# A change to a kernel

A Trainium2 kernel in raw Bass. Each change is traced through the code before it is run; then its result is given, and at the end why.

## The kernel

This version passes the check below. Parts that the changes do not touch are left out, as marked.

~~~python
from contextlib import ExitStack
import concourse.bass as bass
from concourse import mybir
ALU = mybir.AluOpType
ACT = mybir.ActivationFunctionType
AX = mybir.AxisListType
F32 = mybir.dt.float32
F16 = mybir.dt.float16
BF16 = mybir.dt.bfloat16
I32 = mybir.dt.int32
I16 = mybir.dt.int16
P = 128
VOCAB = 25000
EPS = 1e-5
H_SHIFT = 10
# ... lines 16 to 22 stand in the diff
    E = ctx_t.shape[0]
    K = D // P
    TILES = T // P
    JOBS = TILES + E - 1
    C = ids.shape[1]
    PER = VOCAB // E
    assert ids.shape == (P, C) and P * C == T and D * 4 == 2048
    with ExitStack() as stack:
        def sb(name, shape, dt):
            return stack.enter_context(nc.sbuf_tensor(name, shape, dt))
        def psum(name, shape, dt):
            return stack.enter_context(nc.psum_tensor(name, shape, dt))
        def sem(name):
            return stack.enter_context(nc.semaphore(name))
        ident = sb("ident", [P, P], F32)
        ident_bf = sb("ident_bf", [P, P], BF16)
# ... lines 39 to 45 stand in the diff
        iota_job = sb("iota_job", [P, JOBS], F32)
        iota_slot = sb("iota_slot", [P, JOBS], F32)
        minus_half = sb("minus_half", [P, 1], F32)
        ids_s = sb("ids_s", [P, C], I32)
# ... lines 50 to 68 left out
        job_e = sb("job_e", [P, JOBS], F32)
        job_slot = sb("job_slot", [P, JOBS], F32)
        slot_e = sb("slot_e", [P, JOBS], F32)
        mask = sb("mask", [P, JOBS], F32)
        job_expert_i = sb("job_expert_i", [1, JOBS], I32)
# ... lines 74 to 96 stand in the diff
        x1 = sb("x1", [P, TILES * D], F32)
        w32 = sb("w32", [P, E * K * D], F32)
        h2 = w32
        w_hi = sb("w_hi", [P, E * K * D], F16)
        w_lo = sb("w_lo", [P, E * K * D], F16)
        hT_hi = sb("hT_hi", [P, TILES * D], F16)
        hT_lo = sb("hT_lo", [P, TILES * D], F16)
        h = sb("h", [P, D], F32)
        sg = sb("sg", [P, D], F32)
        z = sb("z", [P, D], F32)
        zT_hi = sb("zT_hi", [P, D], F16)
        zT_lo = sb("zT_lo", [P, D], F16)
        bn1 = sb("bn1", [P, 6], F32)
# ... lines 110 to 139 stand in the diff
        ids_loaded, g_loaded, wf_loaded = sem("ids_loaded"), sem("g_loaded"), sem("wf_loaded")
        w_loaded = [sem(f"w_loaded{e}") for e in range(E)]
        x_gathered = [sem(f"x_gathered{i}") for i in range(TILES)]
        stored = sem("stored")
        pool_const, pool_fill = sem("pool_const"), sem("pool_fill")
        route = sem("route")
        sums_done, sort_done = sem("sums_done"), sem("sort_done")
# ... lines 147 to 154 stand in the diff
        h_done, hT_done = sem("h_done"), sem("hT_done")
        hT_hi_done, hT_lo_done = sem("hT_hi_done"), sem("hT_lo_done")
        a_done, silu_done, z_done, zT_done = sem("a_done"), sem("silu_done"), sem("z_done"), sem("zT_done")
        zT_hi_done, zT_lo_done, y_done, x1_done = sem("zT_hi_done"), sem("zT_lo_done"), sem("y_done"), sem("x1_done")
# ... lines 159 to 180 stand in the diff
                         wf_t.rearrange("(k p) f -> p k f", p=P)).then_inc(wf_loaded, 16)
        @block.gpsimd
        def _(pool):
# ... lines 184 to 187 left out
            pool.memset(ident[:, :], 0.0).then_inc(pool_fill, 1)
# ... lines 189 to 196 left out
            pool.iota(iota_q[:, :], [[1, P]], base=0, channel_multiplier=0,
                      allow_small_or_imprecise_dtypes=True).then_inc(pool_const, 1)
            pool.iota(token_no[:, :], [[1, C]], base=0, channel_multiplier=C,
                      allow_small_or_imprecise_dtypes=True).then_inc(pool_const, 1)
            pool.iota(iota_tile[:, :, :], [[0, C], [1, TILES]], base=0, channel_multiplier=0,
                      allow_small_or_imprecise_dtypes=True).then_inc(pool_const, 1)
            pool.iota(iota_job[:, :], [[1, JOBS]], base=0, channel_multiplier=0,
                      allow_small_or_imprecise_dtypes=True).then_inc(pool_const, 1)
            pool.iota(iota_slot[:, :], [[P, JOBS]], base=0, channel_multiplier=1,
                      allow_small_or_imprecise_dtypes=True).then_inc(pool_const, 1)
# ... lines 207 to 214 stand in the diff
                                        bass.IndirectOffsetOnAxis(ap=token_of[:, i:i + 1], axis=0),
                                        bounds_check=T - 1).then_inc(x_gathered[i], 16)
            def rstd_first(i):
# ... lines 218 to 264 stand in the diff
        def _(pe):
            pe.wait_ge(pool_const, 2)
# ... lines 267 to 270 left out
            for c in range(C):
                if c % 4 == 0:
# ... lines 273 to 313 stand in the diff
                    mm = pe.transpose(zT_ps[:, k * P:(k + 1) * P], z[:, k * P:(k + 1) * P], ident[:, :])
                mm.then_inc(zT_done, 1)
            def expert_of(j):
                return pe.value_load(job_expert_i[0:1, bass.ds(j, 1)], min_val=0, max_val=E - 1)
            def tile_of(j):
                return pe.value_load(job_tile_i[0:1, bass.ds(j, 1)], min_val=0, max_val=TILES - 1)
            def job(j):
                tile, expert = tile_of(j), expert_of(j)
# ... lines 322 to 327 stand in the diff
            transpose_h(0)
            pe.wait_ge(jobs_ready, 2)
            for j in range(E):
                job(j)
            with pe.Fori(E, TILES - 1) as j:
# ... lines 333 to 364 stand in the diff
        def _(act):
            act.dma_start(g_s[:, 0:1], g_x.partition_broadcast(P)).then_inc(g_loaded, 16)
            act.dma_start(g_s[:, 1:2], g_f.partition_broadcast(P)).then_inc(g_loaded, 16)
            act.wait_ge(g_loaded, 32)
            act.activation(tg[:, :], g_s[:, :], ACT.Tanh).then_inc(tanh_done, 1)
# ... lines 370 to 432 stand in the diff
            def routed(ins):
                step[0] += 1
                ins.then_inc(route, 1)
                dve.wait_ge(route, step[0])
# ... lines 437 to 455 left out
            dve.wait_ge(pool_const, 5)
            routed(dve.tensor_tensor(hit[:, :, :], iota_tile[:, :, :],
                                     tile_f[:, :].unsqueeze(2).to_broadcast([P, C, TILES]), ALU.is_equal))
            dve.tensor_tensor(pick[:, :, :], hit[:, :, :], token_no[:, :].unsqueeze(2).to_broadcast([P, C, TILES]),
                              ALU.mult)
            for c in range(C):
                dve.tensor_scalar(onehot[:, c, :], iota_q[:, :], q_f[:, c:c + 1], None, ALU.is_equal)\
# ... lines 463 to 468 stand in the diff
            routed(dve.tensor_scalar(start_i[:, :], start_i[:, :], P.bit_length() - 1, None, ALU.logical_shift_right))
            for e in range(1, E):
                ins = dve.tensor_scalar(bound[:, e:e + 1], start_i[:, e:e + 1], float(TILES - 1), float(e),
                                        ALU.min, ALU.add)
            routed(ins)
            dve.wait_ge(pool_const, 7)
            routed(dve.tensor_scalar(job_e[:, :], iota_job[:, :], bound[:, 1:2], None, ALU.is_ge))
            for e in range(2, E):
                routed(dve.scalar_tensor_tensor(out=job_e[:, :], in0=iota_job[:, :], scalar=bound[:, e:e + 1],
# ... lines 478 to 483 stand in the diff
            for e in range(2, E):
# ... lines 485 to 544 stand in the diff
                    .then_inc(hT_lo_done, 1)
            def z_of(j):
# ... lines 547 to 554 stand in the diff
            def add_y(j):
                tile = dve.value_load(job_tile_i[0:1, bass.ds(j, 1)], min_val=0, max_val=TILES - 1)
                dve.wait_ge(y_done, j + 1)
                if not isinstance(j, int) or j > 0:
                    dve.wait_ge(x1_done, j)
                dve.scalar_tensor_tensor(out=block_of(x1, tile), in0=y_ps[:, :], scalar=job_mul[:, bass.ds(j, 1)],
                                         in1=block_of(x1, tile), op0=ALU.mult, op1=ALU.add).then_inc(x1_done, 1)
# ... lines 562 to 666 stand in the diff
    from concourse import mybir as _mybir
    from concourse.bass_utils import run_bass_kernel_spmd as _run
    nc = _bacc.Bacc("TRN2", target_bir_lowering=False, num_devices=1)
    a = {k: _np.asarray(v) for k, v in inputs.items()}
    B, S, D = a["x"].shape
# ... lines 672 to 685 left out
~~~

## The check

Each version is built for the chip and then run in the instruction-level simulator with its race detector on. The run must end, and the outputs must be finite and agree with the reference within bounds. A version can fail by a data race, a semaphore race, a deadlock, NaN or inf, wrong values, a read of memory that it has not written, or a refusal by the build. The simulator fills memory that was never written with NaN and refuses most reads of bytes that still belong to an earlier tile.

## Change 1, to the kernel above

~~~diff
--- before.py
+++ after.py
@@ -16,7 +16,8 @@
 EXP_MASK = 0x7F800000
 ONE = 1 << 23
 BIAS = 127
-W_EXP = 38
+ROW_MIN, ROW_MAX = 34, 104
+NB = 4
 E4M3_MAX = 448.0
 def gated_experts_kernel(nc, x, ids, ctx_t, g_x, g_f, wf_t, out):
     T, D = x.shape
@@ -39,7 +40,10 @@
         below = sb("below", [P, P], F16)
         above = sb("above", [P, P], F16)
         ones_h = sb("ones_h", [P, P], F16)
-        ones_r = sb("ones_r", [2, P], F32)
+        ones_bf = sb("ones_bf", [P, P], BF16)
+        ones_f = sb("ones_f", [P, P], F32)
+        scale_coef = sb("scale_coef", [P, 4], F32)
+        scale_off = sb("scale_off", [P, 4], F32)
         iota_q = sb("iota_q", [P, P], F16)
         iota_tile = sb("iota_tile", [P, C, TILES], F32)
         token_no = sb("token_no", [P, C], F32)
@@ -74,23 +78,21 @@
         job_tile_i = sb("job_tile_i", [1, JOBS], I32)
         g_s = sb("g_s", [P, 2], F32)
         tg = sb("tg", [P, 2], F32)
-        wmax_e = sb("wmax_e", [P, E], F32)
-        wmax = sb("wmax", [P, 2], F32)
-        wmax_g = sb("wmax_g", [2, 1], F32)
-        wmax_d = sb("wmax_d", [2, 2], F32)
-        wmax_b = sb("wmax_b", [P, 2], F32)
-        wexp = sb("wexp", [P, 1], I32)
-        s_w = sb("s_w", [P, 1], I32)
-        inv_a = sb("inv_a", [P, 1], I32)
-        z_mul = sb("z_mul", [P, 1], I32)
-        inv_y = sb("inv_y", [P, 1], I32)
-        y_mul = sb("y_mul", [P, 1], F32)
+        row_sq = sb("row_sq", [P, E], F32)
+        half_i = sb("half_i", [P, E], I32)
+        half_f = sb("half_f", [P, E], F32)
+        w_bits = sb("w_bits", [P, E, 4], I32)
+        job_is = sb("job_is", [P, E, JOBS], F32)
+        job_of = sb("job_of", [P, E, JOBS], F32)
+        job_inv_a = sb("job_inv_a", [P, JOBS], F32)
+        job_z_mul = sb("job_z_mul", [P, JOBS], F32)
         job_mul = sb("job_mul", [P, JOBS], F32)
+        diag = sb("diag", [P, P], F32)
+        wf_max = sb("wf_max", [P, 2], F32)
         wf_scale = sb("wf_scale", [P, 1], F32)
         wf_inv = sb("wf_inv", [P, 1], F32)
         rmax = sb("rmax", [P, TILES], F32)
-        xmax = sb("xmax", [P, 1], F32)
-        xmax_g = sb("xmax_g", [1, 1], F32)
+        xmax = sb("xmax", [P, 2], F32)
         x_scale = sb("x_scale", [P, 1], F32)
         x_inv = sb("x_inv", [P, 1], F32)
         out_scale = sb("out_scale", [P, 1], F32)
@@ -110,30 +112,36 @@
         mv1 = sb("mv1", [P, 2], F32)
         var1 = sb("var1", [P, 1], F32)
         rstd1 = sb("rstd1", [P, 1], F32)
+        nmr1 = sb("nmr1", [P, 1], F32)
         bn2 = sb("bn2", [P, 6], F32)
         mv2 = sb("mv2", [P, 2], F32)
         var2 = sb("var2", [P, 1], F32)
         rstd2 = sb("rstd2", [P, 1], F32)
+        nmr2 = sb("nmr2", [P, 1], F32)
         wf = sb("wf", [P, K * D], BF16)
         wf_v = sb("wf_v", [P, K * D], F32)
         wf_e = sb("wf_e", [P, K * D], BF16)
         wf_m = sb("wf_m", [P, K * D], BF16)
         wf_q = sb("wf_q", [P, K * D], BF16)
-        v = sb("v", [P, 2, D], F32)
-        ve = sb("ve", [P, 2, D], BF16)
-        vm = sb("vm", [P, 2, D], BF16)
-        vt = sb("vt", [P, 2, D], F32)
-        q8 = sb("q8", [P, 2, D], BF16)
-        qT = sb("qT", [P, 2, D], BF16)
-        y8 = sb("y8", [P, 2, D], BF16)
+        v_vt = w_hi[:, :].bitcast(F32)
+        v = v_vt[:, 0:NB * D].rearrange("p (b d) -> p b d", b=NB)
+        vt = v_vt[:, NB * D:2 * NB * D].rearrange("p (b d) -> p b d", b=NB)
+        ve = sb("ve", [P, NB, D], BF16)
+        vm = sb("vm", [P, NB, D], BF16)
+        q8 = sb("q8", [P, NB, D], BF16)
+        qT = sb("qT", [P, NB, D], BF16)
+        y8 = sb("y8", [P, NB, D], BF16)
         a_ps = psum("a_ps", [P, D], F32)
         y_ps = psum("y_ps", [P, D], F32)
         hT_ps = psum("hT_ps", [P, D], F32)
         zT_ps = psum("zT_ps", [P, D], F32)
         r_ps = psum("r_ps", [P, 512], F32)
         c_ps = psum("c_ps", [P, 512], F32)
-        qT_ps = [psum(f"qT_ps{i}", [P, 2 * D], BF16) for i in range(2)]
-        f_ps = [a_ps, y_ps]
+        n_ps = psum("n_ps", [P, 512], F32)
+        m_ps = psum("m_ps", [P, 512], F32)
+        f_ps = [a_ps, y_ps, hT_ps, zT_ps]
+        qT_ps = [n_ps[:, :].bitcast(BF16), r_ps[:, :].bitcast(BF16), c_ps[:, :].bitcast(BF16)]
+        NQ = len(qT_ps)
         base_ps = r_ps[:, 0:E]
         start_ps = c_ps[:, 64:64 + E + 1]
         sort_ps = c_ps[:, 0:TILES]
@@ -147,8 +155,10 @@
         onehot_done = sem("onehot_done")
         tokens_ready, jobs_ready = sem("tokens_ready"), sem("jobs_ready")
         tanh_done = sem("tanh_done")
-        wm_step, wmax_T, wmax_B = sem("wm_step"), sem("wmax_T"), sem("wmax_B")
-        w_scales = sem("w_scales")
+        squares_done, norms_done, norms_read = sem("squares_done"), sem("norms_done"), sem("norms_read")
+        w_scales, job_scales = sem("w_scales"), sem("job_scales")
+        wf_step, wf_max_done, wf_scaled = sem("wf_step"), sem("wf_max_done"), sem("wf_scaled")
+        nmr1_done, nmr2_done = sem("nmr1_done"), sem("nmr2_done")
         w_hi_done, w_lo_done = sem("w_hi_done"), sem("w_lo_done")
         bn1_done, mv1_done, var1_done, rstd1_done = sem("bn1_done"), sem("mv1_done"), sem("var1_done"), sem("rstd1_done")
         bn2_done, mv2_done, var2_done, rstd2_done = sem("bn2_done"), sem("mv2_done"), sem("var2_done"), sem("rstd2_done")
@@ -159,22 +169,35 @@
         h2_done, rmax_done = sem("h2_done"), sem("rmax_done")
         wfv_done, wfe_done, wfm_done, wft_done, wfq_done = (sem("wfv_done"), sem("wfe_done"), sem("wfm_done"),
                                                             sem("wft_done"), sem("wfq_done"))
-        xm_step, xmax_T, xmax_B = sem("xm_step"), sem("xmax_T"), sem("xmax_B")
-        v_done, ve_done, vm_done, vt_done, q8_done = (sem("v_done"), sem("ve_done"), sem("vm_done"), sem("vt_done"),
-                                                      sem("q8_done"))
+        xm_step, xmax_done = sem("xm_step"), sem("xmax_done")
+        v_done, ve_done, vm_done, vt_done = sem("v_done"), sem("ve_done"), sem("vm_done"), sem("vt_done")
+        q8_done = [sem(f"q8_done{i}") for i in range(TILES)]
         qT_done, qT_copied, f_done, y8_done, out_done = (sem("qT_done"), sem("qT_copied"), sem("f_done"),
                                                          sem("y8_done"), sem("out_done"))
+        M_OFF = 64 - BIAS
+        SCALES = [(-1, BIAS + 15 - M_OFF),
+                  (1, BIAS - 15 - H_SHIFT + M_OFF),
+                  (-1, BIAS - 15 - H_SHIFT + 5 - M_OFF),
+                  (3, BIAS - 15 - 5 + 3 * M_OFF)]
+        S_W, INV_A, Z_MUL, INV_Y = range(4)
+        def w_scale(e, n):
+            return w_bits[:, e, n:n + 1].bitcast(F32)
         def chunk(t, i, k):
             return t[:, bass.ds(i * D + k * P, P)]
         def block_of(t, i):
             return t[:, bass.ds(i * D, D)]
         def w_block(t, e, k):
             return t[:, bass.ds(e * (K * D) + k * D, D)]
+        STORE_LAG = 4
+        def on_pool(i):
+            return i % 4 != 3
         block = stack.enter_context(nc.Block())
         @block.sync
         def _(sp):
             sp.dma_start(ids_s[:, :], ids).then_inc(ids_loaded, 16)
             for e in range(E):
+                if e == 2:
+                    sp.wait_ge(x_gathered[1], 16)
                 sp.dma_start(w32[:, e * K * D:(e + 1) * K * D].rearrange("p (k f) -> p k f", k=K),
                              ctx_t[e].rearrange("(k p) f -> p k f", p=P)).then_inc(w_loaded[e], 16)
             sp.dma_start(wf[:, :].rearrange("p (k f) -> p k f", k=K),
@@ -207,8 +230,13 @@
             pool.affine_select(out=ident[:, :], in_=ident[:, :], compare_op=ALU.not_equal, fill=1.0, base=0,
                                pattern=[[-1, P]], channel_multiplier=1).then_inc(pool_const, 1)
             pool.memset(minus_half[:, :], -0.5).then_inc(pool_const, 1)
-            pool.memset(ones_r[:, :], 1.0).then_inc(pool_const, 1)
-            pool.wait_ge(pool_const, 10)
+            pool.memset(ones_bf[:, :], 1.0).then_inc(pool_const, 1)
+            for n, (coef, off) in enumerate(SCALES):
+                pool.memset(scale_coef[:, n:n + 1], float(coef))
+                ins = pool.memset(scale_off[:, n:n + 1], float(off * ONE))
+            ins.then_inc(pool_const, 1)
+            pool.memset(ones_f[:, :], 1.0).then_inc(pool_const, 1)
+            pool.wait_ge(pool_const, 12)
             pool.tensor_copy(ident_bf[:, :], ident[:, :]).then_inc(pool_const, 1)
             def gather(i):
                 pool.indirect_dma_start(block_of(x1, i), None, x,
@@ -218,47 +246,56 @@
                 pool.wait_ge(var1_done, i + 1)
                 if not isinstance(i, int) or i > 0:
                     pool.wait_ge(h_done, i)
+                    pool.wait_ge(nmr1_done, i)
                 pool.tensor_tensor(rstd1[:, :], var1[:, :], minus_half[:, :], ALU.pow)\
                     .then_inc(rstd1_done, 1)
             def rstd_second(i):
                 pool.wait_ge(var2_done, i + 1)
                 if not isinstance(i, int) or i > 0:
                     pool.wait_ge(h2_done, i)
+                    pool.wait_ge(nmr2_done, i)
                 pool.tensor_tensor(rstd2[:, :], var2[:, :], minus_half[:, :], ALU.pow)\
                     .then_inc(rstd2_done, 1)
             def store_tile(i):
                 pool.wait_ge(out_done, i + 1)
                 pool.indirect_dma_start(out, bass.IndirectOffsetOnAxis(ap=token_of[:, i:i + 1], axis=0),
                                         block_of(x1, i), None, bounds_check=T - 1).then_inc(stored, 16)
+            def job(j):
+                if not isinstance(j, int) or j + 2 < TILES:
+                    rstd_first(j + 2)
+                if not isinstance(j, int) or j >= E:
+                    rstd_second(j - E)
             pool.wait_ge(tokens_ready, 1)
-            after_gather = {3: 0, 5: 1, 9: 2, 13: 3}
+            after_gather = {4: 0, 7: 1, 13: 2}
             for i in range(TILES):
                 gather(i)
                 if i in after_gather:
                     rstd_first(after_gather[i])
-            rstd_first(4)
-            pool.wait_ge(wfm_done, 1)
-            for k in range(K):
-                cols = slice(k * D, (k + 1) * D)
-                pool.tensor_tensor(wf_v[:, cols], wf_v[:, cols], wf_m[:, cols], ALU.add).then_inc(wft_done, 1)
-                pool.wait_ge(wft_done, k + 1)
-                pool.tensor_tensor(wf_q[:, cols], wf_v[:, cols], wf_m[:, cols], ALU.subtract).then_inc(wfq_done, 1)
-                if k % 2 == 1:
-                    rstd_first(5 + k // 2)
-            with pool.Fori(E + 3, TILES) as i:
-                rstd_first(i)
-                rstd_second(i - E - 3)
-            for i in range(TILES - E - 3, TILES):
-                rstd_second(i)
+            for j in range(1, E + 1):
+                job(j)
+            with pool.Fori(E + 1, TILES - 2) as j:
+                job(j)
+            for j in range(TILES - 2, TILES + E):
+                job(j)
+                if j == JOBS - 2:
+                    pool.wait_ge(wfm_done, 1)
+                if JOBS - 2 <= j < JOBS:
+                    for k in range((j - JOBS + 2) * K // 2, (j - JOBS + 3) * K // 2):
+                        cols = slice(k * D, (k + 1) * D)
+                        pool.tensor_tensor(wf_v[:, cols], wf_v[:, cols], wf_m[:, cols], ALU.add).then_inc(wft_done, 1)
+                        pool.wait_ge(wft_done, k + 1)
+                        pool.tensor_tensor(wf_q[:, cols], wf_v[:, cols], wf_m[:, cols], ALU.subtract)\
+                            .then_inc(wfq_done, 1)
             for i in range(TILES):
-                pool.wait_ge(vt_done, i + 1)
-                if i >= 2:
-                    pool.wait_ge(qT_done, i - 1)
-                pool.tensor_tensor(q8[:, i % 2, :], vt[:, i % 2, :], vm[:, i % 2, :], ALU.subtract)\
-                    .then_inc(q8_done, 1)
-                if i >= 3:
-                    store_tile(i - 3)
-            for i in range(TILES - 3, TILES):
+                if on_pool(i):
+                    pool.wait_ge(vt_done, i + 1)
+                    if i >= NB:
+                        pool.wait_ge(qT_done, i - NB + 1)
+                    pool.tensor_tensor(q8[:, i % NB, :], vt[:, i % NB, :], vm[:, i % NB, :], ALU.subtract)\
+                        .then_inc(q8_done[i], 1)
+                if i >= STORE_LAG:
+                    store_tile(i - STORE_LAG)
+            for i in range(TILES - STORE_LAG, TILES):
                 store_tile(i)
             pool.wait_ge(stored, 16 * TILES)
         @block.tensor
@@ -273,41 +310,51 @@
                     pe.wait_ge(onehot_done, c + 4)
                 mm = pe.matmul(sort_ps, onehot[:, c, :], pick[:, c, :], start=(c == 0), stop=(c == C - 1))
             mm.then_inc(sort_done, 1)
-            pe.wait_ge(pool_const, 10)
-            pe.wait_ge(wm_step, E + 2)
-            pe.transpose(hT_ps[0:2, 0:P], wmax[:, :], ident[:, :]).then_inc(wmax_T, 1)
-            pe.wait_ge(wm_step, E + 4)
-            pe.matmul(hT_ps[:, P:P + 2], ones_r[:, :], wmax_d[:, :], start=True, stop=True).then_inc(wmax_B, 1)
+            def row_norms(e):
+                if e == 0:
+                    pe.wait_ge(pool_const, 10)
+                else:
+                    pe.wait_ge(norms_read, e)
+                for k in range(K):
+                    pe.wait_ge(squares_done, K * e + k + 1)
+                    mm = pe.matmul(n_ps[:, :], ones_bf[:, :], w_block(w_lo, e, k).bitcast(BF16), start=(k == 0),
+                                   stop=(k == K - 1))
+                mm.then_inc(norms_done, 1)
+            row_norms(0)
+            row_norms(1)
             def transpose_h(i):
                 pe.wait_ge(h_done, i + 1)
-                if isinstance(i, int) and i == 0:
-                    pe.wait_ge(wm_step, E + 5)
                 for k in range(K):
                     mm = pe.transpose(hT_ps[:, k * P:(k + 1) * P], h[:, k * P:(k + 1) * P], ident[:, :])
                 mm.then_inc(hT_done, 1)
-            def product(ps, lhs_hi, lhs_lo, expert):
-                for k in range(K):
+            def product(ps, lhs_hi, lhs_lo, expert, lo_ready, first=None):
+                for k in range(K):
+                    if first is not None:
+                        pe.wait_ge(w_hi_done, K * first + k + 1)
                     pe.matmul(ps, lhs_hi(k), w_block(w_hi, expert, k), start=(k == 0), stop=False)
+                for k in range(K):
+                    if first is not None:
+                        pe.wait_ge(w_lo_done, K * first + k + 1)
                     pe.matmul(ps, lhs_hi(k), w_block(w_lo, expert, k), start=False, stop=False)
+                lo_ready()
                 for k in range(K):
                     mm = pe.matmul(ps, lhs_lo(k), w_block(w_hi, expert, k), start=False, stop=(k == K - 1))
                 return mm
             def up(j, tile, expert):
-                if not isinstance(j, int) or j < TILES:
+                loading = not isinstance(j, int) or j < TILES
+                if loading:
                     pe.wait_ge(hT_hi_done, j + 1)
-                    pe.wait_ge(hT_lo_done, j + 1)
-                if isinstance(j, int) and j < E:
-                    pe.wait_ge(w_hi_done, j + 1)
-                    pe.wait_ge(w_lo_done, j + 1)
-                product(a_ps[:, :], lambda k: chunk(hT_hi, tile, k), lambda k: chunk(hT_lo, tile, k), expert)\
-                    .then_inc(a_done, 1)
+                def lo_ready():
+                    if loading:
+                        pe.wait_ge(hT_lo_done, j + 1)
+                product(a_ps[:, :], lambda k: chunk(hT_hi, tile, k), lambda k: chunk(hT_lo, tile, k), expert,
+                        lo_ready, j if isinstance(j, int) and j < E else None).then_inc(a_done, 1)
             def down(j, expert):
                 pe.wait_ge(zT_hi_done, j + 1)
-                pe.wait_ge(zT_lo_done, j + 1)
                 if not isinstance(j, int) or j > 0:
                     pe.wait_ge(x1_done, j)
                 product(y_ps[:, :], lambda k: zT_hi[:, k * P:(k + 1) * P], lambda k: zT_lo[:, k * P:(k + 1) * P],
-                        expert).then_inc(y_done, 1)
+                        expert, lambda: pe.wait_ge(zT_lo_done, j + 1)).then_inc(y_done, 1)
             def transpose_z(j):
                 pe.wait_ge(z_done, j + 1)
                 for k in range(K):
@@ -322,6 +369,8 @@
                 up(j, tile, expert)
                 if not isinstance(j, int) or j + 1 < TILES:
                     transpose_h(j + 1)
+                if isinstance(j, int) and 2 <= j + 1 < E:
+                    row_norms(j + 1)
                 if not isinstance(j, int) or j > 0:
                     down(j - 1, expert_of(j - 1))
                 transpose_z(j)
@@ -333,32 +382,32 @@
                 job(j)
             for j in range(TILES - 1, JOBS):
                 job(j)
+                if j == TILES - 1:
+                    pe.wait_ge(pool_const, 12)
+                    pe.wait_ge(wf_step, 2)
+                    pe.matmul(m_ps[:, 0:P], ones_f[:, :], diag[:, :], start=True, stop=True).then_inc(wf_max_done, 1)
             down(JOBS - 1, expert_of(JOBS - 1))
-            pe.wait_ge(xm_step, 1)
-            pe.transpose(r_ps[0:1, 0:P], xmax[:, :], ident[:, :]).then_inc(xmax_T, 1)
             pe.wait_ge(xm_step, 2)
-            pe.matmul(r_ps[:, P:P + 1], ones_r[0:1, :], xmax_g[:, :], start=True, stop=True).then_inc(xmax_B, 1)
+            pe.matmul(m_ps[:, P:2 * P], ones_f[:, :], diag[:, :], start=True, stop=True).then_inc(xmax_done, 1)
             def transpose_q(i):
-                pe.wait_ge(q8_done, i + 1)
-                if i >= 2:
-                    pe.wait_ge(qT_copied, i - 1)
-                for k in range(K):
-                    mm = pe.transpose(qT_ps[i % 2][:, k * P:(k + 1) * P], q8[:, i % 2, k * P:(k + 1) * P],
+                pe.wait_ge(q8_done[i], 1)
+                if i >= NQ:
+                    pe.wait_ge(qT_copied, i - NQ + 1)
+                for k in range(K):
+                    mm = pe.transpose(qT_ps[i % NQ][:, k * P:(k + 1) * P], q8[:, i % NB, k * P:(k + 1) * P],
                                       ident_bf[:, :])
                 mm.then_inc(qT_done, 1)
-            pe.wait_ge(pool_const, 11)
+            pe.wait_ge(pool_const, 13)
             pe.wait_ge(wfq_done, K)
             transpose_q(0)
             for i in range(TILES):
                 if i + 1 < TILES:
                     transpose_q(i + 1)
                 pe.wait_ge(qT_copied, i + 1)
-                if i >= 2:
-                    pe.wait_ge(y8_done, i - 1)
-                else:
-                    pe.wait_ge(x1_done, JOBS)
-                for k in range(K):
-                    mm = pe.matmul(f_ps[i % 2][:, :], qT[:, i % 2, k * P:(k + 1) * P], wf_q[:, k * D:(k + 1) * D],
+                if i >= NB:
+                    pe.wait_ge(y8_done, i - NB + 1)
+                for k in range(K):
+                    mm = pe.matmul(f_ps[i % NB][:, :], qT[:, i % NB, k * P:(k + 1) * P], wf_q[:, k * D:(k + 1) * D],
                                    start=(k == 0), stop=(k == K - 1))
                 mm.then_inc(f_done, 1)
         @block.scalar
@@ -370,63 +419,98 @@
             def hT_high(i):
                 act.wait_ge(hT_done, i + 1)
                 act.activation(block_of(hT_hi, i), hT_ps[:, :], ACT.Copy).then_inc(hT_hi_done, 1)
+            def squares(e):
+                act.wait_ge(w_loaded[e], 16)
+                for k in range(K):
+                    act.activation(w_block(w_lo, e, k).bitcast(BF16), w_block(w32, e, k), ACT.Square)\
+                        .then_inc(squares_done, 1)
             def w_high(e):
-                cols = slice(e * K * D, (e + 1) * K * D)
-                act.activation(w_hi[:, cols], w32[:, cols], ACT.Copy, scale=s_w[:, :].bitcast(F32))\
-                    .then_inc(w_hi_done, 1)
+                act.wait_ge(w_scales, e + 1)
+                for k in range(K):
+                    act.activation(w_block(w_hi, e, k), w_block(w32, e, k), ACT.Copy, scale=w_scale(e, S_W))\
+                        .then_inc(w_hi_done, 1)
+            def norm_first(i):
+                act.wait_ge(nmr1_done, i + 1)
+                if not isinstance(i, int) or i > 0:
+                    act.wait_ge(hT_done, i)
+                act.activation(h[:, :], block_of(x1, i), ACT.Identity, bias=nmr1[:, :], scale=rstd1[:, :])\
+                    .then_inc(h_done, 1)
+            def norm_second(i):
+                act.wait_ge(nmr2_done, i + 1)
+                act.activation(block_of(h2, i), block_of(x1, i), ACT.Identity, bias=nmr2[:, :], scale=rstd2[:, :])\
+                    .then_inc(h2_done, 1)
             def silu(j):
                 act.wait_ge(a_done, j + 1)
+                if isinstance(j, int) and j < E:
+                    act.wait_ge(job_scales, 3 * (j + 1))
                 if not isinstance(j, int) or j > 0:
                     act.wait_ge(z_done, j)
-                act.activation(sg[:, :], a_ps[:, :], ACT.Silu, scale=inv_a[:, :].bitcast(F32)).then_inc(silu_done, 1)
+                act.activation(sg[:, :], a_ps[:, :], ACT.Silu, scale=job_inv_a[:, bass.ds(j, 1)]).then_inc(silu_done, 1)
             def zT_high(j):
                 act.wait_ge(zT_done, j + 1)
                 if not isinstance(j, int) or j > 0:
                     act.wait_ge(y_done, j)
                 act.activation(zT_hi[:, :], zT_ps[:, :], ACT.Copy).then_inc(zT_hi_done, 1)
             def job(j):
-                silu(j)
-                if not isinstance(j, int) or j + 1 < TILES:
+                fixed = isinstance(j, int)
+                if not fixed or j < JOBS:
+                    silu(j)
+                if not fixed or j + 1 < TILES:
                     hT_high(j + 1)
-                zT_high(j)
-            act.wait_ge(w_scales, 4)
+                if not fixed or j > E:
+                    norm_second(j - E - 1)
+                if not fixed or j < JOBS:
+                    zT_high(j)
+                if not fixed or j + 2 < TILES:
+                    norm_first(j + 2)
+            squares(0)
             w_high(0)
+            squares(1)
+            norm_first(0)
             hT_high(0)
             w_high(1)
-            for j in range(E):
+            norm_first(1)
+            for j in range(E + 1):
                 job(j)
                 if j + 2 < E:
-                    w_high(j + 2)
-                if j == 1:
-                    act.wait_ge(wm_step, E + 6)
+                    squares(j + 2)
+                if 2 <= j + 1 < E:
+                    w_high(j + 1)
+                if j == E:
+                    act.wait_ge(w_lo_done, K * E)
+            with act.Fori(E + 1, TILES - 2) as j:
+                job(j)
+            for j in range(TILES - 2, TILES + E + 1):
+                job(j)
+                if j == TILES:
+                    act.wait_ge(wf_scaled, 1)
                     act.activation(wf_v[:, :], wf[:, :], ACT.Copy, scale=wf_inv[:, :]).then_inc(wfv_done, 1)
-            with act.Fori(E, TILES - 1) as j:
-                job(j)
-            for j in range(TILES - 1, JOBS):
-                job(j)
             def scaled(i):
-                if i >= 2:
-                    act.wait_ge(vt_done, i - 1)
-                act.activation(v[:, i % 2, :], block_of(h2, i), ACT.Copy, scale=x_inv[:, :]).then_inc(v_done, 1)
+                if i >= NB:
+                    act.wait_ge(vt_done, i - NB + 1)
+                act.activation(v[:, i % NB, :], block_of(h2, i), ACT.Copy, scale=x_inv[:, :]).then_inc(v_done, 1)
             def copy_qT(i):
                 act.wait_ge(qT_done, i + 1)
-                if i >= 2:
-                    act.wait_ge(f_done, i - 1)
-                act.activation(qT[:, i % 2, :], qT_ps[i % 2][:, 0:D], ACT.Copy).then_inc(qT_copied, 1)
+                if i >= NB:
+                    act.wait_ge(f_done, i - NB + 1)
+                act.activation(qT[:, i % NB, :], qT_ps[i % NQ][:, 0:D], ACT.Copy).then_inc(qT_copied, 1)
             def to_bf16(i):
                 act.wait_ge(f_done, i + 1)
-                if i >= 2:
-                    act.wait_ge(out_done, i - 1)
-                act.activation(y8[:, i % 2, :], f_ps[i % 2][:, :], ACT.Copy, scale=out_scale[:, :])\
+                if i >= NB:
+                    act.wait_ge(out_done, i - NB + 1)
+                act.activation(y8[:, i % NB, :], f_ps[i % NB][:, :], ACT.Copy, scale=out_scale[:, :])\
                     .then_inc(y8_done, 1)
-            act.wait_ge(xm_step, 4)
-            scaled(0)
-            scaled(1)
-            for i in range(TILES):
-                copy_qT(i)
-                if i + 2 < TILES:
-                    scaled(i + 2)
-                to_bf16(i)
+            act.wait_ge(xm_step, 5)
+            V_AHEAD, Y_BEHIND = 3, 1
+            for i in range(V_AHEAD):
+                scaled(i)
+            for i in range(TILES + Y_BEHIND):
+                if i < TILES:
+                    copy_qT(i)
+                if i + V_AHEAD < TILES:
+                    scaled(i + V_AHEAD)
+                if i >= Y_BEHIND:
+                    to_bf16(i - Y_BEHIND)
         @block.vector
         def _(dve):
             step = [0]
@@ -463,6 +547,20 @@
                     .then_inc(onehot_done, 1)
             dve.wait_ge(sort_done, 1)
             dve.tensor_copy(token_of[:, :], sort_ps).then_inc(tokens_ready, 1)
+            def w_scaling(e):
+                dve.wait_ge(norms_done, e + 1)
+                dve.tensor_reduce(row_sq[:, e:e + 1], n_ps[:, :], AX.X, ALU.max).then_inc(norms_read, 1)
+                dve.wait_ge(norms_read, e + 1)
+                routed(dve.tensor_scalar(half_i[:, e:e + 1], row_sq[:, e:e + 1].bitcast(I32), 1, EXP_MASK,
+                                         ALU.logical_shift_right, ALU.bitwise_and))
+                routed(dve.tensor_scalar(half_f[:, e:e + 1], half_i[:, e:e + 1], float(ROW_MIN * ONE),
+                                         float(ROW_MAX * ONE), ALU.max, ALU.min))
+                if e == 0:
+                    dve.wait_ge(pool_const, 11)
+                dve.scalar_tensor_tensor(out=w_bits[:, e, :], in0=scale_coef[:, :], scalar=half_f[:, e:e + 1],
+                                         in1=scale_off[:, :], op0=ALU.mult, op1=ALU.add).then_inc(w_scales, 1)
+                dve.wait_ge(w_scales, e + 1)
+            w_scaling(0)
             dve.wait_ge(sums_done, 2)
             dve.tensor_copy(start[:, :], start_ps[:, 0:E])
             routed(dve.tensor_copy(start_i[:, :], start_ps[:, 0:E]))
@@ -478,6 +576,9 @@
                                                 in1=job_e[:, :], op0=ALU.is_ge, op1=ALU.add))
             dve.tensor_copy(job_expert_i[:, :], job_e[0:1, :]).then_inc(jobs_ready, 1)
             dve.tensor_tensor(job_tile_i[:, :], iota_job[0:1, :], job_e[0:1, :], ALU.subtract).then_inc(jobs_ready, 1)
+            for e in range(E):
+                ins = dve.tensor_scalar(job_is[:, e, :], job_e[:, :], float(e), None, ALU.is_equal)
+            routed(ins)
             routed(dve.scalar_tensor_tensor(out=job_slot[:, :], in0=job_e[:, :], scalar=-float(P),
                                             in1=iota_slot[:, :], op0=ALU.mult, op1=ALU.add))
             routed(dve.tensor_scalar(slot_e[:, :], job_slot[:, :], start[:, 1:2], None, ALU.is_ge))
@@ -485,60 +586,44 @@
                 routed(dve.scalar_tensor_tensor(out=slot_e[:, :], in0=job_slot[:, :], scalar=start[:, e:e + 1],
                                                 in1=slot_e[:, :], op0=ALU.is_ge, op1=ALU.add))
             routed(dve.tensor_tensor(mask[:, :], slot_e[:, :], job_e[:, :], ALU.is_equal))
-            wstep = [0]
-            def measured(ins):
-                wstep[0] += 1
-                ins.then_inc(wm_step, 1)
-            for e in range(E):
-                dve.wait_ge(w_loaded[e], 16)
-                measured(dve.tensor_reduce(wmax_e[:, e:e + 1], w32[:, e * K * D:(e + 1) * K * D], AX.X, ALU.max,
-                                           apply_absolute_value=True))
-            dve.wait_ge(wf_loaded, 16)
-            measured(dve.tensor_reduce(wmax[:, 1:2], wf[:, :], AX.X, ALU.max, apply_absolute_value=True))
-            dve.wait_ge(wm_step, E)
-            measured(dve.tensor_reduce(wmax[:, 0:1], wmax_e[:, :], AX.X, ALU.max))
-            dve.wait_ge(wmax_T, 1)
-            measured(dve.tensor_reduce(wmax_g[:, :], hT_ps[0:2, 0:P], AX.X, ALU.max))
-            dve.wait_ge(wm_step, wstep[0])
-            measured(dve.tensor_scalar(wmax_d[:, :], ident[0:2, 0:2], wmax_g[:, 0:1], None, ALU.mult))
-            dve.wait_ge(wmax_B, 1)
-            measured(dve.tensor_copy(wmax_b[:, :], hT_ps[:, P:P + 2]))
-            dve.wait_ge(wm_step, wstep[0])
-            dve.tensor_scalar(wf_scale[:, :], wmax_b[:, 1:2], 1.0 / E4M3_MAX, 1e-12, ALU.mult, ALU.max)\
-                .then_inc(w_scales, 1)
-            routed(dve.tensor_scalar(wexp[:, :], wmax_b[:, 0:1].bitcast(I32), EXP_MASK, None, ALU.bitwise_and))
-            routed(dve.tensor_scalar(wexp[:, :], wexp[:, :], float((BIAS - W_EXP) * ONE), float((BIAS + W_EXP) * ONE),
-                                     ALU.max, ALU.min))
-            dve.tensor_scalar(s_w[:, :], wexp[:, :], -1.0, float((2 * BIAS + 13) * ONE), ALU.mult, ALU.add)\
-                .then_inc(w_scales, 1)
-            dve.tensor_scalar(inv_a[:, :], wexp[:, :], float(-(13 + H_SHIFT) * ONE), None, ALU.add)\
-                .then_inc(w_scales, 1)
-            dve.tensor_scalar(z_mul[:, :], wexp[:, :], -1.0, float((2 * BIAS - 18 - H_SHIFT) * ONE), ALU.mult,
-                              ALU.add).then_inc(w_scales, 1)
-            dve.wait_ge(w_scales, 4)
-            routed(dve.tensor_scalar(inv_y[:, :], wexp[:, :], 3.0, float((-2 * BIAS - 8) * ONE), ALU.mult, ALU.add))
             dve.wait_ge(tanh_done, 1)
-            routed(dve.tensor_tensor(y_mul[:, :], inv_y[:, :].bitcast(F32), tg[:, 0:1], ALU.mult))
-            routed(dve.tensor_scalar(job_mul[:, :], mask[:, :], y_mul[:, 0:1], None, ALU.mult))
-            measured(dve.reciprocal(wf_inv[:, :], wf_scale[:, :]))
+            routed(dve.tensor_scalar(mask[:, :], mask[:, :], tg[:, 0:1], None, ALU.mult))
+            routed(dve.tensor_tensor(job_of[:, :, :], job_is[:, :, :],
+                                     mask[:, :].unsqueeze(1).to_broadcast([P, E, JOBS]), ALU.mult))
+            def job_tables(e):
+                for table, chosen, n in ((job_inv_a, job_is, INV_A), (job_z_mul, job_is, Z_MUL),
+                                         (job_mul, job_of, INV_Y)):
+                    if e == 0:
+                        ins = dve.tensor_scalar(table[:, :], chosen[:, 0, :], w_scale(0, n), None, ALU.mult)
+                    else:
+                        ins = dve.scalar_tensor_tensor(out=table[:, e:], in0=chosen[:, e, e:], scalar=w_scale(e, n),
+                                                       in1=table[:, e:], op0=ALU.mult, op1=ALU.add)
+                    ins.then_inc(job_scales, 1)
+            job_tables(0)
             def w_low(e):
-                cols = slice(e * K * D, (e + 1) * K * D)
-                dve.wait_ge(w_hi_done, e + 1)
-                dve.scalar_tensor_tensor(out=w_lo[:, cols], in0=w32[:, cols], scalar=s_w[:, :].bitcast(F32),
-                                         in1=w_hi[:, cols], op0=ALU.mult, op1=ALU.subtract).then_inc(w_lo_done, 1)
+                for k in range(K):
+                    dve.wait_ge(w_hi_done, K * e + k + 1)
+                    dve.scalar_tensor_tensor(out=w_block(w_lo, e, k), in0=w_block(w32, e, k), scalar=w_scale(e, S_W),
+                                             in1=w_block(w_hi, e, k), op0=ALU.mult, op1=ALU.subtract)\
+                        .then_inc(w_lo_done, 1)
             def stats_first(i):
                 if isinstance(i, int):
                     dve.wait_ge(x_gathered[i], 16)
                 dve.bn_stats(bn1[:, :], block_of(x1, i)).then_inc(bn1_done, 1)
+                dve.wait_ge(bn1_done, i + 1)
+                if not isinstance(i, int) or i > 0:
+                    dve.wait_ge(nmr1_done, i)
             def var_first(i):
                 dve.bn_aggr(mv1[:, :], bn1[:, :]).then_inc(mv1_done, 1)
                 dve.wait_ge(mv1_done, i + 1)
                 dve.tensor_scalar(var1[:, :], mv1[:, 1:2], EPS, 0.25 ** H_SHIFT, ALU.add, ALU.mult)\
                     .then_inc(var1_done, 1)
-            def norm_first(i):
+            def shift_first(i):
                 dve.wait_ge(rstd1_done, i + 1)
-                dve.tensor_scalar(h[:, :], block_of(x1, i), mv1[:, 0:1], rstd1[:, :],
-                                  ALU.subtract, ALU.mult).then_inc(h_done, 1)
+                if not isinstance(i, int) or i > 0:
+                    dve.wait_ge(h_done, i)
+                dve.scalar_tensor_tensor(out=nmr1[:, :], in0=mv1[:, 0:1], scalar=-1.0, in1=rstd1[:, :],
+                                         op0=ALU.mult, op1=ALU.mult).then_inc(nmr1_done, 1)
             def hT_low(i):
                 dve.wait_ge(hT_hi_done, i + 1)
                 dve.tensor_tensor(block_of(hT_lo, i), hT_ps[:, :], block_of(hT_hi, i), ALU.subtract)\
@@ -547,8 +632,8 @@
                 dve.wait_ge(silu_done, j + 1)
                 if not isinstance(j, int) or j > 0:
                     dve.wait_ge(zT_done, j)
-                dve.scalar_tensor_tensor(out=z[:, :], in0=a_ps[:, :], scalar=z_mul[:, :].bitcast(F32), in1=sg[:, :],
-                                         op0=ALU.mult, op1=ALU.mult).then_inc(z_done, 1)
+                dve.scalar_tensor_tensor(out=z[:, :], in0=a_ps[:, :], scalar=job_z_mul[:, bass.ds(j, 1)],
+                                         in1=sg[:, :], op0=ALU.mult, op1=ALU.mult).then_inc(z_done, 1)
             def zT_low(j):
                 dve.wait_ge(zT_hi_done, j + 1)
                 dve.tensor_tensor(zT_lo[:, :], zT_ps[:, :], zT_hi[:, :], ALU.subtract).then_inc(zT_lo_done, 1)
@@ -562,105 +647,132 @@
             def stats_second(i):
                 dve.wait_ge(x1_done, i + E)
                 dve.bn_stats(bn2[:, :], block_of(x1, i)).then_inc(bn2_done, 1)
+                dve.wait_ge(bn2_done, i + 1)
+                if not isinstance(i, int) or i > 0:
+                    dve.wait_ge(nmr2_done, i)
             def var_second(i):
                 dve.bn_aggr(mv2[:, :], bn2[:, :]).then_inc(mv2_done, 1)
                 dve.wait_ge(mv2_done, i + 1)
                 dve.tensor_scalar(var2[:, :], mv2[:, 1:2], EPS, None, ALU.add).then_inc(var2_done, 1)
-            def norm_second(i):
+            def shift_second(i):
                 dve.wait_ge(rstd2_done, i + 1)
-                dve.tensor_scalar(block_of(h2, i), block_of(x1, i), mv2[:, 0:1], rstd2[:, :],
-                                  ALU.subtract, ALU.mult).then_inc(h2_done, 1)
+                if not isinstance(i, int) or i > 0:
+                    dve.wait_ge(h2_done, i)
+                dve.scalar_tensor_tensor(out=nmr2[:, :], in0=mv2[:, 0:1], scalar=-1.0, in1=rstd2[:, :],
+                                         op0=ALU.mult, op1=ALU.mult).then_inc(nmr2_done, 1)
             def max_second(i):
                 dve.wait_ge(h2_done, i + 1)
                 dve.tensor_reduce(rmax[:, bass.ds(i, 1)], block_of(h2, i), AX.X, ALU.max, apply_absolute_value=True)\
                     .then_inc(rmax_done, 1)
             def job(j):
                 fixed = isinstance(j, int)
+                if not fixed or j + 2 < TILES:
+                    stats_first(j + 2)
                 if not fixed or j < JOBS:
                     z_of(j)
+                if not fixed or j + 2 < TILES:
+                    var_first(j + 2)
                 if not fixed or j + 1 < TILES:
                     hT_low(j + 1)
+                if not fixed or j > E:
+                    shift_second(j - E - 1)
+                if not fixed or j > E + 1:
+                    max_second(j - E - 2)
+                if not fixed or 1 <= j <= JOBS:
+                    add_y(j - 1)
                 if not fixed or j + 2 < TILES:
-                    norm_first(j + 2)
-                if not fixed or j + 3 < TILES:
-                    stats_first(j + 3)
-                    dve.wait_ge(bn1_done, j + 4)
-                    dve.wait_ge(h_done, j + 3)
+                    shift_first(j + 2)
+                if not fixed or E <= j < TILES + E:
+                    stats_second(j - E)
                 if not fixed or j < JOBS:
                     zT_low(j)
-                if not fixed or j + 3 < TILES:
-                    var_first(j + 3)
-                if not fixed or 1 <= j <= JOBS:
-                    add_y(j - 1)
-                if not fixed or E <= j < TILES + E:
-                    stats_second(j - E)
-                    dve.wait_ge(bn2_done, j - E + 1)
-                if not fixed or j > E:
-                    norm_second(j - E - 1)
-                if not fixed or j > E:
-                    max_second(j - E - 1)
                 if not fixed or E <= j < TILES + E:
                     var_second(j - E)
             stats_first(0)
-            dve.wait_ge(bn1_done, 1)
             var_first(0)
             w_low(0)
-            norm_first(0)
+            shift_first(0)
             stats_first(1)
-            dve.wait_ge(bn1_done, 2)
+            hT_low(0)
             var_first(1)
-            hT_low(0)
-            norm_first(1)
+            shift_first(1)
+            w_scaling(1)
+            job_tables(1)
             w_low(1)
-            stats_first(2)
-            dve.wait_ge(bn1_done, 3)
-            var_first(2)
-            for j in range(E + 1):
-                job(j)
-                if j + 2 < E:
-                    w_low(j + 2)
-                if j == 2:
+            for j in range(E + 2):
+                job(j)
+                if 2 <= j + 1 < E:
+                    w_scaling(j + 1)
+                    job_tables(j + 1)
+                    w_low(j + 1)
+            for i in range(E + 4, TILES):
+                dve.wait_ge(x_gathered[i], 16)
+            with dve.Fori(E + 2, TILES - 2) as j:
+                job(j)
+            for j in range(TILES - 2, TILES + E + 1):
+                job(j)
+                if j == TILES - 2:
+                    dve.wait_ge(wf_loaded, 16)
+                    dve.tensor_reduce(wf_max[:, 0:1], wf[:, :], AX.X, ALU.max, apply_absolute_value=True)\
+                        .then_inc(wf_step, 1)
+                    dve.wait_ge(wf_step, 1)
+                    dve.tensor_scalar(diag[:, :], ident[:, :], wf_max[:, 0:1], None, ALU.mult).then_inc(wf_step, 1)
+                if j == TILES - 1:
+                    dve.wait_ge(wf_max_done, 1)
+                    routed(dve.tensor_reduce(wf_max[:, 1:2], m_ps[:, 0:P], AX.X, ALU.max))
+                    routed(dve.tensor_scalar(wf_scale[:, :], wf_max[:, 1:2], 1.0 / E4M3_MAX, 1e-12, ALU.mult, ALU.max))
+                    dve.reciprocal(wf_inv[:, :], wf_scale[:, :]).then_inc(wf_scaled, 1)
+                if j == TILES:
                     dve.wait_ge(wfv_done, 1)
                     dve.tensor_scalar(wf_e[:, :].bitcast(I16), wf_v[:, :].bitcast(I16)[:, 1::2], EXP_MASK >> 16, None,
                                       ALU.bitwise_and).then_inc(wfe_done, 1)
                     dve.wait_ge(wfe_done, 1)
                     dve.tensor_scalar(wf_m[:, :], wf_e[:, :], 2.0 ** -6, 1.5 * 2.0 ** 20, ALU.max, ALU.mult)\
                         .then_inc(wfm_done, 1)
-            for i in range(E + 4, TILES):
-                dve.wait_ge(x_gathered[i], 16)
-            with dve.Fori(E + 1, TILES - 3) as j:
-                job(j)
-            for j in range(TILES - 3, TILES + E + 1):
-                job(j)
+            max_second(TILES - 1)
             dve.wait_ge(rmax_done, TILES)
-            dve.tensor_reduce(xmax[:, :], rmax[:, :], AX.X, ALU.max).then_inc(xm_step, 1)
-            dve.wait_ge(xmax_T, 1)
-            dve.tensor_reduce(xmax_g[:, :], r_ps[0:1, 0:P], AX.X, ALU.max).then_inc(xm_step, 1)
-            dve.wait_ge(xmax_B, 1)
-            routed(dve.tensor_scalar(x_scale[:, :], r_ps[:, P:P + 1], 1.0 / E4M3_MAX, 1e-12, ALU.mult, ALU.max))
+            dve.tensor_reduce(xmax[:, 0:1], rmax[:, :], AX.X, ALU.max).then_inc(xm_step, 1)
+            dve.wait_ge(xm_step, 1)
+            dve.tensor_scalar(diag[:, :], ident[:, :], xmax[:, 0:1], None, ALU.mult).then_inc(xm_step, 1)
+            dve.wait_ge(xmax_done, 1)
+            dve.tensor_reduce(xmax[:, 1:2], m_ps[:, P:2 * P], AX.X, ALU.max).then_inc(xm_step, 1)
+            dve.wait_ge(xm_step, 3)
+            routed(dve.tensor_scalar(x_scale[:, :], xmax[:, 1:2], 1.0 / E4M3_MAX, 1e-12, ALU.mult, ALU.max))
             dve.reciprocal(x_inv[:, :], x_scale[:, :]).then_inc(xm_step, 1)
             dve.tensor_tensor(out_scale[:, :], x_scale[:, :], wf_scale[:, :], ALU.mult).then_inc(xm_step, 1)
-            def round_first(i):
-                b = i % 2
+            def grid(i):
+                b = i % NB
                 dve.wait_ge(v_done, i + 1)
                 dve.tensor_scalar(ve[:, b, :].bitcast(I16), v[:, b, :].bitcast(I16)[:, 1::2], EXP_MASK >> 16, None,
                                   ALU.bitwise_and).then_inc(ve_done, 1)
                 dve.wait_ge(ve_done, i + 1)
-                if i >= 2:
-                    dve.wait_ge(q8_done, i - 1)
+                if i >= NB:
+                    dve.wait_ge(q8_done[i - NB], 1)
                 dve.tensor_scalar(vm[:, b, :], ve[:, b, :], 2.0 ** -6, 1.5 * 2.0 ** 20, ALU.max, ALU.mult)\
                     .then_inc(vm_done, 1)
+            def shifted(i):
+                b = i % NB
                 dve.wait_ge(vm_done, i + 1)
                 dve.tensor_tensor(vt[:, b, :], v[:, b, :], vm[:, b, :], ALU.add).then_inc(vt_done, 1)
+            def rounded(i):
+                b = i % NB
+                dve.wait_ge(vt_done, i + 1)
+                if i >= NB:
+                    dve.wait_ge(qT_done, i - NB + 1)
+                dve.tensor_tensor(q8[:, b, :], vt[:, b, :], vm[:, b, :], ALU.subtract).then_inc(q8_done[i], 1)
             def finish(i):
                 dve.wait_ge(y8_done, i + 1)
-                dve.scalar_tensor_tensor(out=block_of(x1, i), in0=y8[:, i % 2, :], scalar=tg[:, 1:2],
+                dve.scalar_tensor_tensor(out=block_of(x1, i), in0=y8[:, i % NB, :], scalar=tg[:, 1:2],
                                          in1=block_of(x1, i), op0=ALU.mult, op1=ALU.add).then_inc(out_done, 1)
-            for i in range(TILES + 2):
+            OUT_BEHIND = 3
+            for i in range(TILES + OUT_BEHIND):
                 if i < TILES:
-                    round_first(i)
-                if i >= 2:
-                    finish(i - 2)
+                    grid(i)
+                    shifted(i)
+                    if not on_pool(i):
+                        rounded(i)
+                if i >= OUT_BEHIND:
+                    finish(i - OUT_BEHIND)
 def kernel(**inputs):
     import numpy as _np
     import concourse.bacc as _bacc
~~~

### Trace

1. The diff in order.
   - Constants: `W_EXP` goes; `ROW_MIN, ROW_MAX` and `NB = 4` come.
   - SBUF: `ones_r` and the `wmax*` family go; `ones_bf`, `ones_f`, `scale_coef/off`, `row_sq`, `half_*`, `w_bits`, `job_is/of`, the job tables, `diag` and `nmr1/2` come. `v` and `vt` become views of `w_hi`; the five bf16 ring buffers grow to four slots.
   - PSUM: two `qT_ps` tensors become `n_ps` and `m_ps`; `f_ps` has four banks, `qT_ps` three.
   - Semaphores: per-expert norm chain, `nmr*_done`, `wf_step`, a list `q8_done`.
   - sync: weight load 2 waits for `x_gathered[1]`.
   - gpsimd: new constants, new rstd order, `wf` rounding moved later, `on_pool` split.
   - tensor: `row_norms`, reordered `product`, two diagonal matmuls.
   - scalar: `squares`, `w_high` per block, both normalisations.
   - vector: `w_scaling`, `job_tables`, `shift_*`, new job order, four-deep tail.

2. Sizes. D=512 and K=4. The gather list reaches 13, and 16 tiles with E=4 fit `h2 = w32` exactly (16·512 = 4·4·512). `v_vt` holds 4·2048/2 = 4096 fp32, and 2·NB·D = 4096, so the views fit if E is at least 4. PSUM: a, y, hT, zT, r, c, n, m are eight banks of 2 KiB. SBUF: five rings gain 10 KiB, `v/vt` give back 8 KiB and the small tables add about 3 KiB. The large printed buffers sum to about 180 KiB, against the roughly 208 KiB usable per partition that the Trainium skill's SBUF page gives. The semaphore count stays below the 256 on the core, of which some are reserved.

3. `pool_const` numbering. The old code reached 10 at `ones_r`; that place is now `ones_bf`. Scale constants make 11, `ones_f` 12, `ident_bf` 13. The waits agree: PE 10 before `row_norms(0)` (covering `ident` too), DVE 11, PE 12 and 13.

4. Scale arithmetic. `n_ps` holds column sums of squares. For a maximum in [0.5, 2), exponent 126 or 127, the shift and mask leave H=63. M_OFF=-63, so S_W = 205-63 = 142, which is 2^15; the largest scaled weight is at most 1.42·2^15, about 46341, below the fp16 limit. INV_A = 39+63 = 102 (2^-25 = 2^-(15+10)). Z_MUL = 170-63 = 107 (2^-20), leaving z at 2^5. INV_Y = 189-82 = 107 (2^-20). Cauchy bounds |a| by about 32, so z stays within 32768. With H=63+n the factors cancel as n, 2n and 3n. At the clamps 34 and 104 all exponents remain between 20 and 230. The values are small multiples of 2^23, exact in fp32.

5. Does `squares` in `w_lo` collide with `w_low`? `w_low(e)` waits `w_hi_done`; `w_high` waits `w_scales`; that follows `norms_done`, set by the last matmul reading the squares. Closed. PE overwrites `n_ps` only after `norms_read >= e`.

6. Start-up cycle? act: squares(0), w_high(0), squares(1), norm_first(0), hT_high(0), w_high(1). DVE: w_scaling(0), w_low(0), shift_first(0), hT_low(0), shift_first(1), w_scaling(1). PE: row_norms(0), row_norms(1), transpose_h(0). row_norms(1) needs `norms_read` 1 and squares(1); act reaches that through `w_scales` 1. Pool gives rstd 0, 1, 2 after gathers 4, 7, 13, and `x_gathered[1]` precedes any of those waits, so weight load 2 is released. No loop.

7. Expert trips. PE job(1) contains row_norms(2); squares(2) follows act job(0). DVE job(1) then runs w_scaling(2) and job_tables(2), releasing act w_high(2) and silu(2), which waits `job_scales` 9. Job j has expert at most j, since its tile is j minus expert, so column j is finished by table j; later tables write only `e:`. z_of reads after `silu_done`, which carries the same wait.

8. Middle trip j=8. Pool: rstd_first(10), rstd_second(4). DVE: stats_first(10), z_of(8), var_first(10), hT_low(9), shift_second(3), max_second(2), add_y(7), shift_first(10), stats_second(4), zT_low(8), var_second(4). rstd_second(3) came from pool job(7), whose var_second(3) was in DVE job(7). max_second(2) needs norm_second(2), act job(7). PE does down(7) before transpose_z(8). Each dependence points backwards or earlier within the trip.

9. Is `hT_ps` overwritten early now that PE waits only `h_done`? norm_first(j+2) waits `nmr1_done`, set by shift_first(j+2), placed after hT_low(j+1) on DVE; hT_high(j+1) precedes norm_first(j+2) on act. Tile 0 and 1 keep this order: hT_low(0) precedes shift_first(1). `h` itself is held by `hT_done`. For `mv1`, `stats_first` waits `nmr1_done >= i` before the next bn_aggr; `rstd1` waits both `h_done` and `nmr1_done`.

10. Aliases. norm_second(0) writes `w32` at act job(E+1), after `act.wait_ge(w_lo_done, K * E)`. Does `scaled(0)` overwrite `w_hi` under down(JOBS-1)? It waits `xm_step` 5, which follows h2 of tile 15; stats_second(15) waits `x1_done` 16+3 = 19 = JOBS, hence the last `y_done`. Closed.

11. `wf` path. DVE sets `wf_step` 2 after job(14); PE reads after job(15); DVE waits `wf_max_done` after its own job(15), which has already supplied z(15). act scales after job(16), DVE masks after job(16), pool starts at j=17 and 18 with k=0,1 and 2,3, reaching `wfq_done` 4. `diag` is rewritten only after `wf_max_done`; the second matmul uses other columns after the first read.

12. Tail. Slot reuse at i=4: v waits `vt_done` 1; vm and vt wait `q8_done[0]`; q8 waits `qT_done` 1; qT waits `f_done` 1; f waits `y8_done` 1; y8 waits `out_done` 1. Three transposing banks wait `qT_copied` i-2. Pool makes q8(8), then store_tile(4), which needs finish(4) in DVE trip 7; DVE grid(8) needs q8(4), already made. act trip 8 to_bf16(7) needs f(7), after transpose_q(8), after q8(8), after DVE trip 8, whose predecessor finish(4) needs only act trip 5. At tile 15 DVE rounds it and finish(15) comes in trip 18. No cycle. Does dropping PE's wait on `x1_done` JOBS expose a_ps or zT_ps? `q8_done[0]` descends from `xm_step` 5, after all readers.

13. Operands. Identity with pointer scale and bias, Square to bf16 and Copy with pointer scale are forms the Trainium skill's ScalarE page describes as accepted. No vector instruction takes two PSUM inputs, and gpsimd touches only SBUF.

14. The riskiest new access is `scaled` writing over `w_hi`, closed by `act.wait_ge(xm_step, 5)`; next is hT_ps reuse, closed by shift_first after hT_low. No step leaves an open fault; the residual doubt is a builder check on the chained bitcast views. The forecast is a pass.

Verdict before the run: it passes the check (chance of passing: 82 in 100).

### Result

The version passed the check.

## Why change 1 passed

A near version failed with a data race:

~~~text
RaceCondition: Single-core race (core 0)
READ(ident) without proper synchronization with prior op WRITE(ident) which is Pool instruction #21, but this READ is only synchronized with Pool instructions through #12.
Prior Instruction I-77 :  PL TensorScalarAffineSelect out=[dt.float32@ident_set:[[128, 128], [1, 128]]] in=[R[Pool_val_1065353216_78], dt.float32@ident_set:[[128, 128], [1, 128]]] base=0 pattern=[[-1, 128]] channel_multiplier=1 compare_op=AluOpType.not_equal fill_value=nan  update:S[pool_const]++1
Current Instruction I-91 :  PL TensorCopy out=[dt.bfloat16@ident_bf_set:[[128, 128], [1, 128]]] in=[dt.float32@ident_set:[[128, 128], [1, 128]]]  update:S[pool_const]++1
~~~

From that version to this one:

~~~diff
--- before.py
+++ after.py
@@ -237,4 +237,5 @@
             ins.then_inc(pool_const, 1)
             pool.memset(ones_f[:, :], 1.0).then_inc(pool_const, 1)
+            pool.wait_ge(pool_const, 12)
             pool.tensor_copy(ident_bf[:, :], ident[:, :]).then_inc(pool_const, 1)
             def gather(i):
~~~

The version holds at `pool.wait_ge(pool_const, 12)`, which stands before `pool.tensor_copy(ident_bf[:, :], ident[:, :])`. `ident` is written by `pool.affine_select`, and the copy follows on the same queue. The near version lacks only that wait. Its message names the pair: the TensorScalarAffineSelect I-77, Pool instruction #21, and the TensorCopy I-91, synchronized only through #12. The rule, from the message and the line that differs: the checker wants a wait or an explicit drain between a Pool write and a later Pool read of the same bytes.

The kernel before the change had `pool.wait_ge(pool_const, 10)` there, just after `ones_r` brought the count to 10. The change replaces `ones_r` by `ones_bf` (10), adds the scale constants (11) and `ones_f` (12), and raises the wait to 12. Twelve is every increment issued so far, so it can be met only when `affine_select` has completed.

The skill's GPSIMD page says queue order is no barrier between Q7 cores, and describes a stale read where a different core wrote the partitions. Here both operands are the whole `ident`, so each core reads what it wrote. The message is stricter than that page; harm on the chip is not run.

The trace's other risks, such as `v` over `w_hi` behind `act.wait_ge(xm_step, 5)`, are closed by printed lines.

The trace in hindsight. Steps 5 to 12 decided it, closing the aliases and ring reuse with waits; recounts agree (JOBS = 19, S_W exponent 142, INV_Y 107).

Step 3 counted `pool_const` to 13 and listed the waits of PE and DVE, but passed over Pool's own `pool.wait_ge(pool_const, 12)`, the line the near version shows to matter. Step 14 named `scaled` over `w_hi` as riskiest instead.

Step 2 infers 16 tiles and E=4 from `after_gather` and the alias, since the shapes are not printed. Its 3 KiB for the small tables is loose: the printed shapes of the new ones come to about 2.2 KiB, which changes nothing. Step 3's count up to 9 rests on left-out lines, fixed by the old wait of 10. The pass settles the doubt over chained bitcast views for build and simulator.

To carry over. When a change adds or replaces Pool constants, recount the semaphore and check that Pool's own wait still stands, at a count that covers the write, between the instruction that writes a constant and the Pool instruction that reads it.
